# A change to a kernel

A Trainium2 kernel in raw Bass. Each change is traced through the code before it is run; then its result is given, and at the end why.

## The inputs

From the reference program:

~~~python
kernel_name = 'mk_flamingo_gated_d1_seqx_r2_9a1a53'
~~~

The reference program's inputs, by name, type and shape:

~~~text
x: float32 [8, 512, 512]
ctx_1024: float32 [8, 512, 512]
g_xattn: float32 [1]
g_ffn: float32 [1]
L0_xattn_w_sim: float32 [1536]
L0_xattn_b_sim: float32 [1]
L0_xattn_W_qv: float32 [2048, 512]
L0_xattn_b_qv: float32 [512]
L0_ffn_Wq: float32 [512, 512]
L0_ffn_Wk: float32 [512, 512]
L0_ffn_Ws: float32 [512, 40]
L0_ffn_Wd: float32 [512, 40]
L0_ffn_Wv: float32 [5, 512, 64]
L0_ffn_Wo: float32 [5, 64, 512]
~~~

## The kernel

This version passes the check below. Parts that the changes do not touch are left out, as marked.

~~~python
from contextlib import ExitStack
import concourse.bass as bass
from concourse import mybir
F32 = mybir.dt.float32
F32R = mybir.dt.float32r
I32 = mybir.dt.int32
BF16 = mybir.dt.bfloat16
ALU = mybir.AluOpType
ACT = mybir.ActivationFunctionType
AX_X = mybir.AxisListType.X
P = 128
EPS = 1e-5
PASSES = ((0, 0), (0, 1), (1, 0))
def mean_rstd(dve, part, stats, size, mean, work, rstd, done, count):
# ... lines 15 to 21 left out
    elif part == 1:
# ... lines 23 to 26 left out
    elif part == 2:
        written(5)
        dve.scalar_tensor_tensor(var, diff, 0.25, var, ALU.mult, ALU.add).then_inc(done, 1)
    elif part == 3:
        written(6)
        dve.tensor_scalar(guess.bitcast(I32), var.bitcast(I32), 1, None, ALU.logical_shift_right).then_inc(done, 1)
    elif part == 4:
# ... lines 34 to 36 left out
    else:
# ... lines 38 to 40 left out
        elif part % 3 == 0:
# ... lines 42 to 46 left out
def cross_attention(nc, x, ctx, ctx_t, g_xattn, w_sim, w_sim_cols, b_sim, w_qv, b_qv, x1, x1_norm):
    B, T, D = x.shape
    NT, ND = T // P, D // P
    assert NT == ND == 4
    with ExitStack() as mem:
# ... lines 52 to 88 left out
        all_stats = sb("all_stats", [P, B * NT, 6])
        all_mean = sb("all_mean", [P, B * NT])
        all_work = sb("all_work", [P, 5, B * NT])
# ... lines 92 to 128 left out
        all_stats_done = sem("all_stats_done")
# ... lines 130 to 179 left out
        def _(sp):
# ... lines 181 to 222 left out
            with sp.Fori(0, B - 2) as b:
                next_loads(b, True)
            next_loads(B - 2, False)
            for t in range(NT):
                store(B - 1, t)
            sp.wait_ge(x1_stored, B * NT * 16)
        @block.gpsimd
        def _(pool):
# ... lines 231 to 257 left out
            with pool.Fori(0, B - 1) as b:
                rest(b)
                ctx_lo(b + 1)
            rest(B - 1)
        @block.scalar
        def _(act):
# ... lines 264 to 325 left out
            with act.Fori(0, B - 1) as b:
# ... lines 327 to 332 left out
        def _(dve):
# ... lines 334 to 365 left out
            def front(b, first):
# ... lines 367 to 371 left out
                if not first:
                    residual(b - 1, 0)
                    residual(b - 1, 1)
                    x1_row_stats(b - 1, 0)
# ... lines 376 to 378 left out
                    scaled_e(b, k, first)
                    if k >= 1:
                        scaled_e_lo(b, k - 1)
                scaled_e_lo(b, ND - 1)
                if not first:
                    x1_row_stats(b - 1, 1)
            def row_max(b, t):
                dve.wait_ge(s_ready, b * NT + t + 1)
                dve.tensor_reduce(nmax[:, t:t + 1], ps_s[:, t % 2, :], AX_X, ALU.max, negate=True).then_inc(
                    nmax_ready, 1)
            def normalise(b, t):
                dve.wait_ge(a_exp, b * NT + t + 1)
                dve.reciprocal(rden[:, t:t + 1], den[:, t:t + 1]).then_inc(rden_ready, 1)
                dve.wait_ge(rden_ready, b * NT + t + 1)
                dve.tensor_scalar(a_sb[:, t % 2, :], a_sb[:, t % 2, :], rden[:, t:t + 1], None,
                                  ALU.mult).then_inc(a_ready, 1)
            def probs_lo(b, t):
                dve.wait_ge(at_hi, b * NT + t + 1)
                dve.tensor_tensor(a_t2[:, 1, :, t * P:(t + 1) * P], ps_t[:],
                                  a_t2[:, 0, :, t * P:(t + 1) * P].bitcast(F32), ALU.subtract).then_inc(at_lo, 1)
            def softmax(b, first):
                for t in range(NT):
                    row_max(b, t)
                    normalise(b, t)
                    if t == NT - 1:
                        dve.wait_ge(nmax_ready, b * NT + NT)
                        dve.scalar_tensor_tensor(mtot[:], nmax[:], -1.0, ew1[:], ALU.mult, ALU.add).then_inc(b_dve, 1)
                    probs_lo(b, t)
                    if t == 0 and not first:
                        residual(b - 1, 2)
                    if t == 1 and not first:
                        x1_row_stats(b - 1, 2)
                dve.wait_ge(b_dve, b * 6 + 1)
                dve.reduce_max(pmax[:], mtot[:], AX_X).then_inc(b_dve, 1)
                if not first:
                    residual(b - 1, NT - 1)
            def attended(b, first, more):
                if not first:
                    x1_row_stats(b - 1, NT - 1)
                if more:
                    row_stats(b + 1)
                    for part in range(2):
                        root(b + 1, part)
                for k in range(ND):
                    dve.wait_ge(ht_hi, b * ND + k + 1)
                    dve.tensor_tensor(tmp[:, k, :], ps_h[:, k % 2, :], e_t[:, k, :], ALU.mult).then_inc(eh_ready, 1)
                    dve.tensor_tensor(h_t2[:, 1, k, :], ps_h[:, k % 2, :], h_t2[:, 0, k, :].bitcast(F32),
                                      ALU.subtract).then_inc(ht_lo, 1)
                    if k == 0:
                        dve.wait_ge(b_pe, b * 4 + 1)
                        dve.tensor_reduce(gmax[:], ps_b[0:1, 0:P], AX_X, ALU.max, negate=True).then_inc(b_dve, 1)
                    elif k == 1:
                        dve.wait_ge(b_pe, b * 4 + 2)
                        dve.tensor_copy(ngmax[:], ps_b[:, 0:1]).then_inc(b_dve, 1)
                    elif k == 2:
                        dve.wait_ge(b_pe, b * 4 + 3)
                        dve.reciprocal(rtot[:], ps_b[:, 0:1]).then_inc(b_dve, 1)
                        dve.wait_ge(b_dve, b * 6 + 5)
                        dve.tensor_scalar(batt[:], bexp[:], rtot[:, 0:1], None, ALU.mult).then_inc(b_dve, 1)
                    if more:
                        for part in range(2 + 3 * k, 5 + 3 * k):
                            root(b + 1, part)
                dve.wait_ge(b_pe, b * 4 + 4)
                for k in range(ND):
                    if k >= 2:
                        dve.wait_ge(hc_ready, b * ND + k - 1)
                    dve.tensor_tensor_reduce(out=junk[:, k % 2, :], in0=e_t[:, k, :], in1=ps_b[:], scale=1.0, scalar=0.0,
                                             op0=ALU.mult, op1=ALU.add, accum_out=hc[:, k:k + 1]).then_inc(hc_ready, 1)
                dve.wait_ge(wraw_loaded, 2 * 16)
                for k in range(ND):
                    dve.wait_ge(hc_ready, b * ND + k + 1)
                    dve.wait_ge(eh_lo, b * ND + k + 1)
                    dve.scalar_tensor_tensor(tmp[:, k, :], wc_raw[:, k, :], hc[:, k:k + 1], we_raw[:, k, :],
                                             ALU.mult, ALU.add).then_inc(wec_ready, 1)
                if not first:
                    keep_stats(b - 1)
                if more:
                    normalise_x(b + 1, 0)
                    normalise_x(b + 1, 1)
            def residual(b, t):
                if t == 0:
                    dve.wait_ge(xb_ready, b + 1)
# ... lines 461 to 468 stand in the diff
            def keep_stats(b):
                dve.wait_ge(x1_stats_done, b * NT + NT)
                dve.tensor_scalar(all_stats[:, bass.ds(b * NT, NT), :], x1_stats[:], 1.0, None,
                                  ALU.mult).then_inc(all_stats_done, 1)
            row_stats(0)
            for part in range(ROOT_PARTS):
                root(0, part)
            dve.wait_ge(const_loaded, 5 * 16)
            normalise_x(0, 0)
            normalise_x(0, 1)
            front(0, True)
            dve.wait_ge(gate_ready, 1)
            dve.tensor_scalar(bias_row[:], bias_row[:], gate[:, 0:1], None, ALU.mult).then_inc(bias_ready, 1)
            softmax(0, True)
            attended(0, True, True)
            with dve.Fori(0, B - 2) as b:
                front(b + 1, False)
                softmax(b + 1, False)
                attended(b + 1, False, True)
            front(B - 1, False)
            softmax(B - 1, False)
            attended(B - 1, False, False)
            for t in range(NT):
                residual(B - 1, t)
            for t in range(NT):
                x1_row_stats(B - 1, t)
            keep_stats(B - 1)
            dve.wait_ge(all_stats_done, B)
            all_rstd = x1_norm[:, 0]
            for part in range(ROOT_PARTS):
                mean_rstd(dve, part, all_stats[:], D, all_mean[:], all_work[:], all_rstd, x1_newton, 0)
            dve.wait_ge(x1_newton, ROOT_STEPS)
            dve.scalar_tensor_tensor(x1_norm[:, 1], all_mean[:], -1.0, all_rstd, ALU.mult,
                                     ALU.mult).then_inc(x1_newton, 1)
            dve.wait_ge(x1_newton, ROOT_STEPS + 1)
        @block.tensor
        def _(pe):
            pe.wait_ge(ident_ready, 3)
            def product(out, left, right, start, stop):
                n = 0
                for k in range(ND):
                    for l, r in PASSES:
                        n += 1
                        last = pe.matmul(out, left(l, k), right(r, k), start=start and n == 1,
                                         stop=stop and n == ND * len(PASSES))
                return last
            def turn_e(b, t):
                pe.wait_ge(e_ready, b * NT + t + 1)
                if t:
                    pe.wait_ge(et_copied, b * NT + t)
                for k in range(ND):
                    last = pe.transpose(ps_t[:, k, :], e_sb[:, t % 2, k * P:(k + 1) * P], ident[:])
                last.then_inc(et_ps, 1)
            def scores(b, t):
                if t == 0:
                    pe.wait_ge(es_lo, b * ND + ND)
                    pe.wait_ge(ct_lo, b * ND + ND)
                if t >= 2:
                    pe.wait_ge(a_exp, b * NT + t - 1)
                product(ps_s[:, t % 2, :], lambda l, k: es_t2[:, l, k, t * P:(t + 1) * P],
                        lambda r, k: c_t2[:, r, k, :], True, True).then_inc(s_ready, 1)
            def turn_a(b, t):
                pe.wait_ge(a_ready, b * NT + t + 1)
                if t == 0:
                    pe.wait_ge(et_copied, b * NT + NT)
                else:
                    pe.wait_ge(at_lo, b * NT + t)
                for k in range(NT):
                    last = pe.transpose(ps_t[:, k, :], a_sb[:, t % 2, k * P:(k + 1) * P], ident[:])
                last.then_inc(at_ps, 1)
            def attend(b, k):
                if k == 0:
                    pe.wait_ge(at_lo, b * NT + NT)
                    pe.wait_ge(c_lo, b * NT + NT)
                if k >= 2:
                    pe.wait_ge(ht_lo, b * ND + k - 1)
                product(ps_h[:, k % 2, :], lambda l, j: c_2[:, l, j, k * P:(k + 1) * P],
                        lambda r, j: a_t2[:, r, j, :], True, True).then_inc(ht_ps, 1)
            def row_weights(b, step):
                if step == 0:
                    pe.wait_ge(b_dve, b * 6 + 2)
                    pe.transpose(ps_b[0:1, 0:P], pmax[:], ident[:]).then_inc(b_pe, 1)
                elif step == 1:
                    pe.wait_ge(b_dve, b * 6 + 3)
                    pe.matmul(ps_b[:, 0:1], ones[0:1, :], gmax[:], start=True, stop=True).then_inc(b_pe, 1)
                elif step == 2:
# ... lines 555 to 562 left out
            def feats(b, t, part):
# ... lines 564 to 571 left out
                elif part == 1:
# ... lines 573 to 591 left out
            def softmax(b, first):
                scores(b, 0)
                for t in range(NT):
                    if not first:
                        feats(b - 1, *LAST_FEATS[t])
                    elif t + 1 < NT:
# ... lines 598 to 604 left out
            with pe.Fori(0, B - 1) as b:
                first_feats(b, True)
                softmax(b + 1, False)
            first_feats(B - 1, False)
            for t, part in LAST_FEATS:
                feats(B - 1, t, part)
def expert_attention(nc, x1, x1_norm, g_ffn, wq, wk, w_vsd, wo, out):
    B, T, D = x1.shape
    NT, ND = T // P, D // P
    H, DH = 8, 64
    NV = wo.shape[0]
    E = NV // DH
    NL = H * E
    NX = NV + 2 * NL
    PAIRS = H // 2
    KZ = -(-NV // P)
    SCALE = float(DH) ** -0.5
    assert NT == ND == 4 and 2 * DH == P and w_vsd.shape[1] == NX and wq.shape[1] == D and H * DH == D
    SHARED = KZ * P - NV
    def tile_at(k):
        return min(k * P, NV - P)
    STEPS = H * NT
    LAG = 2
    SPLIT_LAG = LAG + 1
    PV_AT = [NT + LAG + 1, NT + LAG + 2, NT + LAG + 3, NT + LAG + 3]
    SUM_AT = PV_AT[-1] + 1
    TURN_O_AT = SUM_AT + NT + 3
    PAIR = 2 * NT
    PARTS = 2
    VALUE_AT = [5, 12, 18, 23]
    TURN_Z_AT = TURN_O_AT + PAIR * (PAIRS - 1) + 4
    PLAN = {-11: [("turn_y", 0, 0), ("turn_y", 1, 0)], -10: [("turn_y", 2, 0), ("turn_y", 3, 0)]}
    Q_AT = [(-6, -6), (2, 2), (6, 7), (18, 18)]
    K_AT = [(-2, -2), (3, 4), (8, 10), (19, 20)]
    EXPERTS_AT = [-9, -8, -5, -4]
    for p in range(PAIRS):
        PLAN.setdefault(TURN_O_AT + PAIR * p, []).append(("turn_o", p, 0))
        for part in range(PARTS):
            PLAN.setdefault(Q_AT[p][part], []).append(("q", p, part))
            PLAN.setdefault(K_AT[p][part], []).append(("k", p, part))
    for t in range(NT):
        PLAN.setdefault(EXPERTS_AT[t], []).append(("experts", t, 0))
        PLAN.setdefault(TURN_Z_AT + 1 + t, []).append(("result", t, 0))
    PLAN[TURN_Z_AT] = [("turn_z", k, 0) for k in range(KZ)]
    NORMALISE_AT = min(PLAN) - 2
    GATES_AT = EXPERTS_AT[-1] + 1
    CUT = 21
    EARLY = CUT - 2
    assert CUT - STEPS <= min(PLAN) and EARLY - STEPS <= NORMALISE_AT
    assert max(PLAN) < CUT + STEPS and max(PLAN) + 1 < EARLY + STEPS
    RING = 3
    ORDER = []
    for n in range(CUT, CUT + STEPS):
        for what in PLAN.get(n, []) + PLAN.get(n - STEPS, []):
            if what[2] == 0:
                ORDER.append(what[:2])
    assert len(ORDER) % RING == 0 and all(n < CUT for what in ORDER[-RING:] for n in PLAN if what + (0,) in PLAN[n])
    def bank_of(what):
        return ORDER.index(what) % RING
    def ended(n):
        return [what[:2] for what in PLAN.get(n, []) if what[0] not in "qk" or what[2] == PARTS - 1]
    with ExitStack() as mem:
# ... lines 667 to 676 left out
        wo2 = sb("wo2", [P, 2, KZ, D], F32R)
# ... lines 678 to 682 left out
        xv = sb("xv", [P, NT, E, DH])
        logits = sb("logits", [P, 2, NT * H, E])
        beaten = sb("beaten", [P, 2 * NT * H, E, E], BF16)
        rank = logits[:].rearrange("p s g e -> p (s g) e")
        pick = sb("pick", [P, 2, NT, H, E])
        sig = sb("sig", [P, NT * H, E])
        coef = sb("coef", [P, H, NT, E])
# ... lines 690 to 698 left out
        z_tmp = sb("z_tmp", [P, NT, E, DH])
        z_t2 = sb("z_t2", [P, 2, KZ, T], F32R)
        x_res = sb("x_res", [P, NT, D])
        norm = sb("norm", [P, 2, NT])
        nmax = sb("nmax_2", [P, STEPS])
        den = sb("den_2", [P, H, NT])
        rden = sb("rden_2", [P, H, NT])
# ... lines 706 to 716 left out
        w_loaded = {name: [sem(f"{name}_loaded{k}") for k in range(KZ if name == "wo" else ND)]
# ... lines 718 to 767 left out
        WEIGHT_TILES = [(name, k) for name in ("wq", "wk", "wx", "wo") for k in range(KZ if name == "wo" else ND)]
        def of(dram, b):
            return dram[bass.ds(b, 1)].rearrange("o p t d -> (o p) t d")
        def own_rows(name, k):
            return slice(SHARED if (name, k) == ("wo", KZ - 1) else 0, P)
# ... lines 773 to 776 left out
        def passing(name, k):
            turn = WEIGHT_TILES.index((name, k)) % len(PASS)
# ... lines 779 to 785 left out
        COMPARISONS = 2 * (E - 1)
        V_STEPS = 2 * E - 1
# ... lines 788 to 790 left out
        Z_STEPS = 2 * H - 1
        def mix_product(eng, done, tiles, b, h):
            p, a = h // 2, h % 2
            zv = z[:, tiles, :].rearrange("p t (e k) -> p t e k", e=E)
            if a == 0:
                eng.wait_ge(attn_ready, b * PAIRS + p + 1)
            eng.wait_ge(coef_ready, b * PAIRS + p + 1)
            if h:
                eng.wait_ge(done, b * Z_STEPS + 2 * h - 1)
            shape = [P, tiles.stop - tiles.start, E, DH]
            eng.tensor_tensor(z_tmp[:, tiles] if h else zv, attn[:, tiles, a, :].unsqueeze(2).broadcast_to(shape),
                              coef[:, h, tiles, :].unsqueeze(3).broadcast_to(shape), ALU.mult).then_inc(done, 1)
        def mix_sum(eng, done, tiles, b, h):
            if h:
                zv = z[:, tiles, :].rearrange("p t (e k) -> p t e k", e=E)
# ... lines 806 to 811 left out
        def _(sp):
# ... lines 813 to 816 left out
            def spread_q(b, p):
                sp.wait_ge(q_lo, b * PAIRS + p + 1)
# ... lines 819 to 853 left out
            with sp.Fori(0, B - 2) as b:
                steady(b, True)
            steady(B - 2, False)
            spread_q(B - 1, 3)
            store(B - 1)
            sp.wait_ge(out_stored, B * NT * 16)
        @block.gpsimd
        def _(pool):
            pool.memset(ident[:], 0.0).then_inc(cleared, 1)
            pool.memset(beaten[:], 0.0).then_inc(cleared, 1)
            pool.memset(wo2[0:SHARED, :, KZ - 1, :].bitcast(F32), 0.0).then_inc(cleared, 1)
# ... lines 865 to 870 left out
            def mix_values(b, p, first=False):
                count = (b * PAIRS + p) * V_STEPS
# ... lines 873 to 875 left out
                if p >= 2 or not first:
                    pool.wait_ge(v_lo, b * PAIRS + p - 1)
                acc = v_acc[:, p % 2]
                shape = [P, NT, 2, DH]
                for e in range(E):
# ... lines 881 to 893 left out
            with pool.Fori(0, B - 1) as b:
# ... lines 895 to 902 left out
            mix_values(B - 1, 3)
            for p in range(PAIRS):
                mix_pair(B - 1, p)
        @block.scalar
        def _(act):
# ... lines 908 to 912 left out
            def normalise(b):
                act.wait_ge(norm_ready, b + 1)
                act.wait_ge(x1_loaded, b * 16 + 16)
                for t in (2, 3):
                    act.activation(stage[:, t, :], stage[:, t, :], ACT.Identity, bias=norm[:, 1, t:t + 1],
                                   scale=norm[:, 0, t:t + 1]).then_inc(y_act, 1)
            def scores_exp(b, n, first):
                act.wait_ge(nmax_ready, b * STEPS + n + 1)
                if n >= 2 or not first:
                    act.wait_ge(pt_ps, b * STEPS + n - 1)
                act.activation(probs[:, n % 2, :], ps_s[:, n % 2, :], ACT.Exp, bias=nmax[:, n:n + 1],
                               accum_out=den[:, n // NT, n % NT:n % NT + 1]).then_inc(p_exp, 1)
            def probs_hi(b, n, first):
                h, t = n // NT, n % NT
                act.wait_ge(pt_ps, b * STEPS + n + 1)
                if t == 0 and (h >= 2 or not first):
                    act.wait_ge(o_ps, b * H + h - 1)
                act.activation(pt2[:, h % 2, 0, :, t * P:(t + 1) * P], ps_p[:, n % 2], ACT.Copy).then_inc(pt_hi, 1)
            def value_hi(b, p, first):
                act.wait_ge(v_steps, (b * PAIRS + p + 1) * V_STEPS)
                if p >= 2 or not first:
                    act.wait_ge(o_ps, b * H + 2 * p - 2)
                act.activation(pair_values(p, 0), v_acc[:, p % 2], ACT.Copy).then_inc(v_hi, 1)
            def out_half(b, h, first):
                act.wait_ge(o_ps, b * H + h + 1)
                if h or not first:
                    act.wait_ge(o_ready, b * H + h)
                act.activation(o_tmp[DH:P, :], ps_o[0:DH, :], ACT.Copy).then_inc(o_half, 1)
            def part_hi(b, name, n, first):
                ps = ps_r[:, bank_of((name, n)), :]
                if name == "turn_y":
                    act.wait_ge(yt_ps, b * NT + n + 1)
                    if n == 0 and not first:
                        act.wait_ge(k_ps, b * PAIRS)
                    act.activation(y_t2[:, 0, :, n * P:(n + 1) * P], ps.rearrange("p (k t) -> p k t", k=ND),
                                   ACT.Copy).then_inc(yt_hi, 1)
                elif name == "experts":
                    act.wait_ge(ex_ps, b * NT + n + 1)
                    if n == 0 and not first:
                        act.wait_ge(v_steps, b * PAIRS * V_STEPS)
                        act.wait_ge(mask_ready, b)
                    act.activation(logits[:, :, n * H:(n + 1) * H, :],
                                   ps[:, NV:NX].rearrange("p (s h e) -> p s h e", s=2, h=H),
                                   ACT.Copy).then_inc(logits_ready, 1)
                    act.activation(xv[:, n], ps[:, 0:NV].rearrange("p (e k) -> p e k", e=E),
                                   ACT.Copy).then_inc(xv_ready, 1)
                elif name == "q":
                    act.wait_ge(q_ps, b * PAIRS + n + 1)
                    if n:
                        act.wait_ge(q_spread[(n - 1) % 2], b * (PAIRS * 32) + ((n - 1) // 2 + 1) * 64)
                    elif not first:
                        act.wait_ge(q_spread[1], b * (PAIRS * 32))
                    act.activation(q_nat[:, 0, :], ps, ACT.Copy, scale=SCALE).then_inc(q_hi, 1)
                elif name == "k":
                    act.wait_ge(k_ps, b * PAIRS + n + 1)
# ... lines 968 to 970 left out
                elif name == "turn_o":
                    act.wait_ge(to_ps, b * PAIRS + n + 1)
# ... lines 973 to 977 left out
                elif name == "turn_z":
                    act.wait_ge(zt_ps, b * KZ + n + 1)
                    act.activation(z_t2[:, 0, n, :], ps, ACT.Copy).then_inc(zt_hi, 1)
            def step(b, n, first=False):
                for h in range(H):
                    if n == NT * h + SUM_AT:
                        out_half(b, h, first)
                if 0 <= n - SPLIT_LAG < STEPS:
                    probs_hi(b, n - SPLIT_LAG, first)
                if 0 <= n < STEPS:
                    scores_exp(b, n, first)
                for name, i in ended(n - 1):
                    if name != "turn_z":
                        part_hi(b, name, i, first)
                if n == TURN_Z_AT:
                    for k in range(KZ):
                        part_hi(b, "turn_z", k, first)
                if n in VALUE_AT:
                    value_hi(b, VALUE_AT.index(n), first)
                if n == NORMALISE_AT:
                    normalise(b)
                if n == GATES_AT:
                    act.wait_ge(logits_ready, b * NT + NT)
                    act.activation(sig[:], logits[:, 0], ACT.Exp, scale=-1.0).then_inc(sig_exp, 1)
            for n in range(EARLY - STEPS, EARLY):
                step(0, n, True)
            with act.Fori(0, B - 1) as b:
                for n in range(EARLY, EARLY + STEPS):
                    step(b, n)
                    step(b + 1, n - STEPS)
            for n in range(EARLY, EARLY + STEPS):
                step(B - 1, n)
        @block.vector
        def _(dve):
            def take_norm(b):
                if not (isinstance(b, int) and b == 0):
                    dve.wait_ge(y_act, b * 2)
                dve.tensor_scalar(norm[:], x1_norm[:, :, bass.ds(b * NT, NT)], 1.0, None, ALU.mult).then_inc(norm_ready, 1)
            def normalise(b):
                dve.wait_ge(norm_ready, b + 1)
                dve.wait_ge(x1_loaded, b * 16 + 16)
                for t in (0, 1):
                    dve.tensor_scalar(stage[:, t, :], stage[:, t, :], norm[:, 0, t:t + 1], norm[:, 1, t:t + 1], ALU.mult,
                                      ALU.add).then_inc(y_dve, 1)
            def row_max(b, n):
                dve.wait_ge(s_ready, b * STEPS + n + 1)
                dve.tensor_reduce(nmax[:, n:n + 1], ps_s[:, n % 2, :], AX_X, ALU.max, negate=True).then_inc(nmax_ready, 1)
            def probs_lo(b, n):
                h, t = n // NT, n % NT
                dve.wait_ge(pt_hi, b * STEPS + n + 1)
                dve.tensor_tensor(pt2[:, h % 2, 1, :, t * P:(t + 1) * P], ps_p[:, n % 2],
                                  pt2[:, h % 2, 0, :, t * P:(t + 1) * P].bitcast(F32), ALU.subtract).then_inc(pt_lo, 1)
            def value_lo(b, p):
                dve.wait_ge(v_hi, b * PAIRS + p + 1)
                dve.tensor_tensor(pair_values(p, 1), v_acc[:, p % 2], pair_values(p, 0).bitcast(F32),
                                  ALU.subtract).then_inc(v_lo, 1)
            def out_sum(b, h, first):
                p, a = h // 2, h % 2
                dve.wait_ge(o_half, b * H + h + 1)
                if a == 0 and (p or not first):
                    dve.wait_ge(to_ps, b * PAIRS + p)
                dve.tensor_tensor(o_t[head_rows(a), :], ps_o[DH:P, :], o_tmp[DH:P, :], ALU.add).then_inc(o_ready, 1)
            def row_sums(b, p):
                dve.wait_ge(p_exp, b * STEPS + PAIR * p + PAIR)
                heads = slice(2 * p, 2 * p + 2)
                dve.reciprocal(rden[:, heads, :], den[:, heads, :]).then_inc(rden_ready, 1)
            def coefficients(b, p):
                heads = slice(2 * p, 2 * p + 2)
                dve.wait_ge(rden_ready, b * PAIRS + p + 1)
                if p == 0:
                    dve.wait_ge(mask_ready, b + 1)
                dve.tensor_tensor(coef[:, heads], pick[:, 1, :, heads, :].rearrange("p t h e -> p h t e"),
                                  rden[:, heads, :].unsqueeze(3).broadcast_to([P, 2, NT, E]),
                                  ALU.mult).then_inc(coef_ready, 1)
            def part_lo(b, name, n):
                ps = ps_r[:, bank_of((name, n)), :]
                if name == "turn_y":
                    cols = slice(n * P, (n + 1) * P)
                    dve.wait_ge(yt_hi, b * NT + n + 1)
                    dve.tensor_tensor(y_t2[:, 1, :, cols], ps.rearrange("p (k t) -> p k t", k=ND),
                                      y_t2[:, 0, :, cols].bitcast(F32), ALU.subtract).then_inc(yt_lo, 1)
                elif name == "q":
                    dve.wait_ge(q_hi, b * PAIRS + n + 1)
                    dve.scalar_tensor_tensor(q_nat[:, 1, :], ps, SCALE, q_nat[:, 0, :].bitcast(F32), ALU.mult,
                                             ALU.subtract).then_inc(q_lo, 1)
                elif name == "k":
                    for a in range(2):
                        own, other = head_rows(a), head_rows(1 - a)
                        dve.wait_ge(k_hi, b * H + 2 * n + a + 1)
                        dve.tensor_tensor(k_st[other, n % 2, a, :], ps[own, :], k_st[own, n % 2, a, :].bitcast(F32),
                                          ALU.subtract).then_inc(k_lo, 1)
                elif name == "turn_z":
                    dve.wait_ge(zt_hi, b * KZ + n + 1)
                    dve.tensor_tensor(z_t2[:, 1, n, :], ps, z_t2[:, 0, n, :].bitcast(F32),
                                      ALU.subtract).then_inc(zt_lo, 1)
                elif name == "result":
                    if n == 0:
                        dve.wait_ge(xres_loaded, b * 16 + 16)
                        dve.wait_ge(gate_ready, 1)
                    dve.wait_ge(res_ps, b * NT + n + 1)
                    dve.scalar_tensor_tensor(x_res[:, n, :], ps, gate[:, 0:1], x_res[:, n, :],
                                             ALU.mult, ALU.add).then_inc(out_ready, 1)
            def compare(b, experts):
                dve.wait_ge(logits_ready, b * NT + NT)
                flat = logits[:].rearrange("p s g e -> p (s g) e")
                groups = 2 * NT * H
                for k in experts:
                    for others, before in ((slice(k + 1, E), ALU.is_gt), (slice(0, k), ALU.is_ge)):
                        if others.stop > others.start:
                            dve.tensor_tensor(beaten[:, :, k, others], flat[:, :, others],
                                              flat[:, :, k:k + 1].broadcast_to([P, groups, others.stop - others.start]),
                                              before).then_inc(compared, 1)
            def count_better(b):
                dve.wait_ge(sig_exp, b + 1)
                dve.tensor_scalar(sig[:], sig[:], 1.0, None, ALU.add).then_inc(gates, 1)
                dve.wait_ge(compared, (b + 1) * COMPARISONS)
                dve.tensor_reduce(rank, beaten[:], AX_X, ALU.add).then_inc(gates, 1)
            def route_values(b, first):
                dve.wait_ge(gates, b * 3 + 1)
                dve.reciprocal(sig[:], sig[:]).then_inc(gates, 1)
                if not first:
                    dve.wait_ge(v_steps, b * PAIRS * V_STEPS)
                dve.wait_ge(gates, b * 3 + 3)
                dve.scalar_tensor_tensor(pick[:, 0].rearrange("p t h e -> p (t h) e"), rank[:, 0:NT * H], 1.5, sig[:],
                                         ALU.is_lt, ALU.mult).then_inc(pick_ready, 1)
            def route_out(b, first):
                if not first:
# ... lines 1105 to 1145 stand in the diff
                    if (n, place) == (PAIR * p + PAIR, 0):
                        row_sums(b, p)
                    if (n, place) == (PAIR * p + PAIR, 2):
                        coefficients(b, p)
                    for (step_at, place_at), mix, h in zip(MIX_LAST if p == PAIRS - 1 else MIX_PLACES,
                                                           (mix_product, mix_sum) * 2, (0, 0, 1, 1)):
                        if (n, place) == (at + step_at, place_at):
                            mix(dve, z_dve, slice(0, vector_tiles(p)), b, 2 * p + h)
            MIX_PLACES = [(2, 0), (2, 2), (3, 1), (4, 0)]
# ... lines 1155 to 1171 stand in the diff
            def wait_read(b, what):
                name, n = what
                if name == "turn_y":
                    pe.wait_ge(yt_lo, b * NT + n + 1)
                elif name == "experts":
                    pe.wait_ge(logits_ready, b * NT + n + 1)
                    pe.wait_ge(xv_ready, b * NT + n + 1)
                elif name == "q":
                    pe.wait_ge(q_lo, b * PAIRS + n + 1)
                elif name == "k":
                    pe.wait_ge(k_lo, b * H + 2 * n + 2)
                elif name == "turn_o":
                    pe.wait_ge(attn_ready, b * PAIRS + n + 1)
                elif name == "turn_z":
                    pe.wait_ge(zt_lo, b * KZ + n + 1)
                else:
                    pe.wait_ge(out_ready, b * NT + n + 1)
            AHEAD = {what[:2] for n in PLAN if n < CUT for what in PLAN[n]}
            def wait_bank(b, what, first, last):
                place = ORDER.index(what) - RING
                while True:
                    before = ORDER[place]
                    offset = (before in AHEAD) - (what in AHEAD) - (place < 0)
                    if not (first and offset < 0) and not (last and offset > 0):
                        wait_read(b + offset, before)
                        return
                    place -= RING
                    if first and place < 0:
                        return
            def shared_part(b, name, n, part, first, last):
                ps = ps_r[:, bank_of((name, n)), :]
                if part == 0:
                    wait_bank(b, (name, n), first, last)
                if name == "turn_y":
                    pe.wait_ge(*((y_dve, b * 2 + n + 1) if n < 2 else (y_act, b * 2 + n - 1)))
                    for k in range(ND):
                        end = pe.transpose(ps[:, k * P:(k + 1) * P], stage[:, n, k * P:(k + 1) * P], ident[:])
                    end.then_inc(yt_ps, 1)
                elif name in "qk":
                    if part == 0:
                        pe.wait_ge(yt_lo, b * NT + NT)
                        if first:
                            pe.wait_ge(w_lo["w" + name], ND)
                    w2 = wq2 if name == "q" else wk2
                    every = [(k, l, r) for k in range(ND) for l, r in PASSES]
                    size = len(every) // PARTS
                    for m in range(part * size, part * size + size):
                        k, l, r = every[m]
                        end = pe.matmul(ps, w2[:, l, k, n * P:(n + 1) * P], y_t2[:, r, k, :], start=m == 0,
                                        stop=m == len(every) - 1)
                    if part == PARTS - 1:
                        end.then_inc(q_ps if name == "q" else k_ps, 1)
                elif name == "experts":
                    pe.wait_ge(yt_lo, b * NT + n + 1)
                    if first:
                        pe.wait_ge(w_lo["wx"], ND)
                    every = [(k, l, r) for k in range(ND) for l, r in PASSES]
                    for m, (k, l, r) in enumerate(every):
                        end = pe.matmul(ps[:, 0:NX], y_t2[:, l, k, n * P:(n + 1) * P], wx2[:, r, k, :], start=m == 0,
                                        stop=m == len(every) - 1)
                    end.then_inc(ex_ps, 1)
                elif name == "turn_o":
                    pe.wait_ge(o_ready, b * H + 2 * n + 2)
                    for t in range(NT):
                        end = pe.transpose(ps[:, t * P:(t + 1) * P], o_t[:, t * P:(t + 1) * P], ident[:])
                    end.then_inc(to_ps, 1)
                elif name == "turn_z":
                    if n == 0:
                        pe.wait_ge(z_dve, (b + 1) * Z_STEPS)
                        pe.wait_ge(z_pool, (b + 1) * Z_STEPS)
                    for t in range(NT):
                        end = pe.transpose(ps[:, t * P:(t + 1) * P], z[:, t, tile_at(n):tile_at(n) + P], ident[:])
                    end.then_inc(zt_ps, 1)
                else:
                    if n == 0:
                        pe.wait_ge(zt_lo, b * KZ + KZ)
                        pe.wait_ge(w_lo["wo"], KZ)
                    every = [(k, l, r) for k in range(KZ) for l, r in PASSES]
# ... lines 1250 to 1253 left out
            def scores(b, n, first):
                h, t = n // NT, n % NT
                slot, a = h // 2 % 2, h % 2
                if n % PAIR == 0:
                    pe.wait_ge(q_spread[slot], b * (PAIRS * 32) + (h // 4 + 1) * 64)
                    pe.wait_ge(k_lo, b * H + h + 2)
                if n >= 2 or not first:
                    pe.wait_ge(p_exp, b * STEPS + n - 1)
# ... lines 1262 to 1265 left out
            def turn_probs(b, n, first):
                pe.wait_ge(p_exp, b * STEPS + n + 1)
                if n >= 2 or not first:
                    pe.wait_ge(pt_lo, b * STEPS + n - 1)
# ... lines 1270 to 1272 left out
            def values(b, h, k, first):
                if k == 0:
                    pe.wait_ge(pt_lo, b * STEPS + NT * h + NT)
                    pe.wait_ge(v_lo, b * PAIRS + h // 2 + 1)
                    if h or not first:
                        pe.wait_ge(o_ready, b * H + h)
# ... lines 1279 to 1283 left out
            def step(b, n, first=False, last=False):
                if 0 <= n < STEPS:
                    scores(b, n, first)
                if 0 <= n - LAG < STEPS:
                    turn_probs(b, n - LAG, first)
                for h in range(H):
                    for k in range(NT):
                        if n == NT * h + PV_AT[k]:
                            values(b, h, k, first)
                for name, i, part in PLAN.get(n, []):
                    shared_part(b, name, i, part, first, last)
            for n in range(CUT - STEPS, CUT):
                step(0, n, first=True)
            with pe.Fori(0, B - 1) as b:
                for n in range(CUT, CUT + STEPS):
                    step(b, n)
                    step(b + 1, n - STEPS)
            for n in range(CUT, CUT + STEPS):
                step(B - 1, n, last=True)
def program(nc, x, ctx, ctx_t, g_xattn, g_ffn, w_sim, w_sim_cols, b_sim, w_qv, b_qv, wq, wk, w_vsd, wo, x1, out):
    B, T, _ = x.shape
    with nc.sbuf_tensor("x1_norm", [P, 2, B * T // P], F32) as x1_norm:
        cross_attention(nc, x, ctx, ctx_t, g_xattn, w_sim, w_sim_cols, b_sim, w_qv, b_qv, x1, x1_norm)
        expert_attention(nc, x1, x1_norm, g_ffn, wq, wk, w_vsd, wo, out)
def kernel(x, ctx_1024, g_xattn, g_ffn, L0_xattn_w_sim, L0_xattn_b_sim, L0_xattn_W_qv, L0_xattn_b_qv,
# ... lines 1309 to 1314 left out
    D = x.shape[2]
# ... lines 1316 to 1339 left out
    x1 = nc.dram_tensor("x1_dram", x.shape, F32, kind="Internal").ap()
# ... lines 1341 to 1343 left out
~~~

## The check

Each version is built for the chip and then run in the instruction-level simulator with its race detector on. The run must end, and the outputs must be finite and agree with the reference within bounds. A version can fail by a data race, a semaphore race, a deadlock, NaN or inf, wrong values, a read of memory that it has not written, or a refusal by the build. The simulator fills memory that was never written with NaN and refuses most reads of bytes that still belong to an earlier tile.

## Change 1, to the kernel above

~~~diff
--- before.py
+++ after.py
@@ -461,8 +461,8 @@
                 dve.wait_ge(feat_ps, b * NT + t + 1)
                 dve.scalar_tensor_tensor(x_sb[:, t, :], ps_f[:, t % 2, :], gate[:, 0:1], x_sb[:, t, :],
                                          ALU.mult, ALU.add).then_inc(x1_ready, 1)
-            def x1_row_stats(b, t):
-                if t == 0 and not (isinstance(b, int) and b == 0):
+            def x1_row_stats(b, t, first=False):
+                if t == 0 and not first:
                     dve.wait_ge(all_stats_done, b)
                 dve.wait_ge(x1_ready, b * NT + t + 1)
                 dve.bn_stats(x1_stats[:, t, :], x_sb[:, t, :]).then_inc(x1_stats_done, 1)
@@ -1105,41 +1105,40 @@
                     dve.wait_ge(coef_ready, b * PAIRS)
                 dve.tensor_scalar(pick[:, 1].rearrange("p t h e -> p (t h) e"), rank[:, NT * H:], 1.5, None,
                                   ALU.is_lt).then_inc(mask_ready, 1)
-            def step(b, n, first=False):
-                if 0 <= n < STEPS:
-                    row_max(b, n)
-                spread(b, n, 0)
-                if n == NORMALISE_AT:
-                    take_norm(b)
-                if 0 <= n - SPLIT_LAG < STEPS:
-                    probs_lo(b, n - SPLIT_LAG)
-                for h in range(H):
-                    if n == NT * h + SUM_AT:
-                        out_sum(b, h, first)
-                spread(b, n, 1)
-                for p in range(PAIRS):
-                    if ("q", p) in ended(n - 1 if p == 0 else n - 2):
-                        part_lo(b, "q", p)
-                if n == TURN_Z_AT:
-                    for k in range(KZ):
-                        part_lo(b, "turn_z", k)
-                if n - 1 in VALUE_AT:
-                    value_lo(b, VALUE_AT.index(n - 1))
-                for name, i in ended(n - 1):
-                    if name in ("turn_y", "k", "result"):
-                        part_lo(b, name, i)
-                if n == GATES_AT:
-                    compare(b, range(0, E // 2))
-                if n == GATES_AT + 1:
-                    compare(b, range(E // 2, E))
-                if n == -1:
-                    count_better(b)
-                if n == 0:
-                    route_values(b, first)
-                    route_out(b, first)
-                if n == NORMALISE_AT:
-                    normalise(b)
-                spread(b, n, 2)
+            def step(b, n, part, first=False):
+                spread(b, n, part)
+                if part == 0:
+                    if n == NORMALISE_AT:
+                        take_norm(b)
+                    if 0 <= n - SPLIT_LAG < STEPS:
+                        probs_lo(b, n - SPLIT_LAG)
+                    for h in range(H):
+                        if n == NT * h + SUM_AT:
+                            out_sum(b, h, first)
+                elif part == 1:
+                    for p in range(PAIRS):
+                        for what in "qk":
+                            if (what, p) in ended(n - 1 if p == 0 else n - 2):
+                                part_lo(b, what, p)
+                    if n == TURN_Z_AT:
+                        for k in range(KZ):
+                            part_lo(b, "turn_z", k)
+                    if n - 1 in VALUE_AT:
+                        value_lo(b, VALUE_AT.index(n - 1))
+                    for name, i in ended(n - 1):
+                        if name in ("turn_y", "result"):
+                            part_lo(b, name, i)
+                    if n == GATES_AT:
+                        compare(b, range(0, E // 2))
+                    if n == GATES_AT + 1:
+                        compare(b, range(E // 2, E))
+                    if n == -1:
+                        count_better(b)
+                    if n == 0:
+                        route_values(b, first)
+                        route_out(b, first)
+                    if n == NORMALISE_AT:
+                        normalise(b)
             def spread(b, n, place):
                 for p in range(PAIRS):
                     at = PAIR * p + TURN_O_AT
@@ -1155,17 +1154,25 @@
             MIX_LAST = [(1, 2), (2, 0), (2, 2), (3, 0)]
             dve.wait_ge(cleared, 3)
             for n in range(EARLY - STEPS, EARLY):
-                step(0, n, True)
+                if n >= 0:
+                    row_max(0, n)
+                for part in range(3):
+                    step(0, n, part, True)
                 if n == NORMALISE_AT:
                     for name, k in WEIGHT_TILES:
                         if name in ("wx", "wo"):
                             take_weight_lo(dve, name, k)
             with dve.Fori(0, B - 1) as b:
                 for n in range(EARLY, EARLY + STEPS):
-                    step(b, n)
-                    step(b + 1, n - STEPS)
+                    row_max(*((b, n) if n < STEPS else (b + 1, n - STEPS)))
+                    for part in range(3):
+                        step(b, n, part)
+                        step(b + 1, n - STEPS, part)
             for n in range(EARLY, EARLY + STEPS):
-                step(B - 1, n)
+                if n < STEPS:
+                    row_max(B - 1, n)
+                for part in range(3):
+                    step(B - 1, n, part)
         @block.tensor
         def _(pe):
             pe.wait_ge(ident_ready, 1)
~~~

### Trace

1. The diff in order.
 - Hunk 1: `x1_row_stats` takes `first=False`. The guard on `dve.wait_ge(all_stats_done, b)` becomes `t == 0 and not first`. It touches `x1_stats` and `all_stats_done`.
 - Hunk 2: the vector queue's `step(b, n)` is cut into `step(b, n, part)`. Each part begins with `spread(b, n, part)`. Part 0 has `take_norm`, `probs_lo`, `out_sum`. Part 1 has the q, k, turn_z, value, turn_y and result splits, the comparisons, `count_better`, `route_values`, `route_out` and `normalise`. Part 2 has `spread` only. The k split moves to one step later for p >= 1. It touches `k_lo`, `ps_r`, `k_st`, `pick`, `coef`, `coef_ready`, `mask_ready`.
 - Hunk 3: `row_max` is hoisted to the head of each step. In the `Fori`, parts of `step(b, n, part)` and `step(b + 1, n - STEPS, part)` alternate. It touches `nmax`, `ps_s` and every semaphore named above.

2. Hunk 1. Does the new guard add a wait that cannot be met? No printed call passes `first`. In the `Fori(0, B - 2)` the argument is `b + 1 - 1`, a loop value, so the old guard emitted the same wait. The printed calls with a Python integer use B-2 (`front(B - 1, ...)`) and B-1 (the tail). The old guard suppressed the wait only when that integer was 0, where the new wait is for a value of 0, already true. `keep_stats(b - 1)` is issued before the next batch's `x1_row_stats(b, 0)`, so the count reaches b. Closed.

3. Constants for the second phase. NT=4, H=8, STEPS=32, PAIR=8, TURN_O_AT=17, TURN_Z_AT=41+4=45, SUM_AT=10, CUT=21, EARLY=19, NORMALISE_AT=-13, GATES_AT=-3. The assertion `len(ORDER) % RING == 0` has 24+KZ entries, so KZ is a multiple of 3; NX must fit the 512-column bank, which gives KZ=3 and 27 entries.
 ORDER is y0 y1 y2 y3 ex0 ex1 o1 q0 ex2 ex3 k0 o2 q1 k1 q2 k2 o3 z0 z1 z2 r0 r1 r2 r3 o0 q3 k3.

4. The delayed k split. Do scores or a bank reuse need `k_lo` too early?
 - k1 ends at 4, is split at 6, and is needed by scores at 8.
 - k2 ends at 10, is split at 12, and is needed at 16.
 - k3 ends at 20, is split at 22, and is needed at 24.
 - Banks: o3 (step 41) needs k1, split at merged step 38. z1 (45) needs k2, split at 44.
 - y2 of the next batch, at merged step 22, needs k3, split at step 22 part 1 of batch b. Before that split the vector queue needs `row_max(b, 22)`, whose scores precede y2 on TensorE. It also needs `probs_lo(b, 19)` and `out_sum(b, 3)`, whose sources were issued by TensorE at step 21. `k_hi` for k3 comes at ACT step 21. So y2 is released. y3 then needs y0's split, in `step(b + 1, -10, 1)`, and y0 was issued at 21. No cycle here.

5. The hoisted `row_max`. For n=32 and up it waits for `scores(b + 1, n - 32)`, which TensorE issues after its own `step(b, n)`. Does that TensorE step need something the vector queue now issues later?
 - `turn_probs(b, n - 2)` needs `probs_lo(n - 4)`, issued at step n-1.
 - `values(b, h, 0)` at 4h+7 needs `probs_lo(4h+3)` at 4h+6 and `out_sum(h-1)` at 4h+6.
 - turn_o p at 8p+17 needs `out_sum(2p+1)` at 8p+14.
 - The turn_z transposes at 45 need the last vector mix, at 41+3=44 place 0.
 - r0 at 46 needs the turn_z splits of step 45.
 Every need lies in an earlier step, so the hoist closes.

6. The interleaving. At which merged steps does the b+1 half depend on something in a later part of the b half? Candidates are the part 1 actions of batch b+1 against `spread(b, n, 2)`.
 - `compare(b + 1, ...)` at n=29 and 30 waits `logits_ready`, an ACT count. `count_better(b + 1)` at n=31 waits `sig_exp` and `compared`, and `compared` was completed in step 30. Nothing in a later part is needed.
 - `route_values(b + 1, False)` and `route_out(b + 1, False)` run when `n - STEPS == 0`, so at n=32 in part 1.

7. Step n=32 in `spread(b, 32, place)`. For p=3, `PAIR * p + PAIR` is 32. `if (n, place) == (PAIR * p + PAIR, 0): row_sums(b, p)` gives `row_sums(b, 3)` in part 0. `if (n, place) == (PAIR * p + PAIR, 2): coefficients(b, p)` gives `coefficients(b, 3)` in part 2. That call reads `pick[:, 1]` of batch b and ends with `.then_inc(coef_ready, 1)`.

8. `route_out(b + 1, False)` contains, under `if not first:`, `dve.wait_ge(coef_ready, b * PAIRS)`. With b+1 this asks for 4(b+1). It protects `pick[:, 1]`, which the following `tensor_scalar` overwrites. Loop trip b=0 by hand:
 - Coefficients of batch 0 for p=0, 1, 2 come at n=8, 16 (prologue) and 24 (loop). After n=31 `coef_ready` is 3.
 - n=32: `row_max(1, 0)`; part 0 of batch 0 with `row_sums(0, 3)`; part 0 of batch 1.
 - Part 1 of batch 0, then part 1 of batch 1: `route_values(1)`, then `route_out(1)` waits `coef_ready >= 4`.
 - The fourth increment is `coefficients(0, 3)`, in `step(0, 32, 2)`, after that wait in the same vector stream.

9. Can another increment raise `coef_ready` to 4? The printed increment is the one in `coefficients`, on the vector engine. Other printed uses, as in `mix_product`, are waits. The passing order makes four per batch consistent with `b * PAIRS + p + 1`, so a further increment would break those waits. Can the vector queue pass the wait? The Trainium skill's TensorE page says ACT/DVE queues are strict FIFO, and the wait stands ahead in the same stream. Before the change all of `step(b, 32)`, place 2 included, came before `step(b + 1, 0)`, so the count was 4 on arrival.

10. Is the wait reached, or does an earlier fault come first? `route_values(1)` waits `v_steps >= PAIRS * V_STEPS`, from batch 0's value mixes. Their source, `pick[:, 0]` of batch 0, was written in the prologue, and the last pair is consumed by `value_hi` at 23, so that wait is met. `gates` reaches 6: two from `count_better(1)` at n=31 and the third from the reciprocal itself. Steps 19 to 31 showed no other cycle, and their relative order changes are guarded by waits. Other engines then stall: `row_max(1, 1)` is never issued, so ACT's `scores_exp(1, 1)` has no `nmax_ready`, and nothing frees the vector queue.

11. Other placements, briefly. `probs_lo` and `out_sum` of the two batches never meet in one step (b ends at 34 and 38; b+1 begins at 35 and 42), so their counts keep order. The epilogue has one batch and is harmless. The prologue passes `first=True`, so the wait is skipped there.

12. Weighing. Hunk 1, the k delay and the hoisted `row_max` close. The interleaving makes the vector queue wait at loop step 32 for its own later `coefficients(b, 3)`. This holds on every schedule in the first loop trip, before any output of batch 0 is complete. The forecast is a deadlock.

Verdict before the run: it deadlocks (chance of passing: 2 in 100).

### Result

The version deadlocked.

~~~text
DeadlockException: Deadlock detected!
simulate(): machine quiescent with 15 timeline(s) still parked — deadlock:
  Core 0: DVE waits for an instruction of its own.
  The program has branches, so an instruction said to be still to come may never run.
  Core 0: DVE is stuck at I-3719 (TensorScalarPtr, kernel.py:1106): coef_ready_2 (Sem224) is 3 and must be >= 4. DVE I-3594 (TensorTensor, kernel.py:1049) adds 1 on each pass of its loop, and DVE is stuck in that loop at I-3719; 5 more instructions would add to it.
  Core 0: PE is stuck at I-4900 (Matmult, kernel.py:1278): pt_lo_2 (Sem217) is 30 and must be >= 31. DVE I-3483 (TensorTensor, kernel.py:1028) adds 1 on each pass of its loop, and DVE is stuck in that loop at I-3719; 47 more instructions would add to it.
  Core 0: SP is stuck at I-2062 (DMACopy, kernel.py:82
~~~

## Trying a fix

Step 8 of the trace found it: `coef_ready_2` is 3 and must be >= 4 at DVE I-3719, the `tensor_scalar` of `route_out(1, False)`; the fourth increment, in `coefficients(0, 3)`, stands behind it. The repair must put `coefficients(b, 3)` first; place 1 does so and keeps the interleaving.

~~~diff
--- before.py
+++ after.py
@@ -1145,5 +1145,5 @@
                     if (n, place) == (PAIR * p + PAIR, 0):
                         row_sums(b, p)
-                    if (n, place) == (PAIR * p + PAIR, 2):
+                    if (n, place) == (PAIR * p + PAIR, 1):
                         coefficients(b, p)
                     for (step_at, place_at), mix, h in zip(MIX_LAST if p == PAIRS - 1 else MIX_PLACES,
~~~

`step(b, 32, 1)` starts with `spread`, so the fourth increment precedes `step(b + 1, 0, 1)` and its wait. `row_sums` stays in part 0 and supplies `rden_ready`. The mixes start later and stay in the b half. The risk is an earlier overwrite of `coef` while the pool reads it; the value splits at steps 6, 13, 19 and 24 likely order that already. A fault hidden beyond step 32 remains possible, but the bank and count order closes. Chance of passing: 87 in 100.

The patched version passed the check.

The run confirms that moving `coefficients` from place 2 to place 1 removes the deadlock and leaves no fault for the check to find; the patched version was not run on a chip. The patch cures the fault. It gives up the later place of all four `coefficients` calls. Calling `route_out` after `spread` in part 2 would also put the increment ahead of the wait; that version was not run. The forecast's "likely" on the pool's reads rests on left-out lines.

## Why change 1 failed

The rule comes from the code: a wait on the vector queue must not stand ahead of the only increment that can meet it on that same queue. The original kernel was protected by issuing the whole of `step(b, n)` before `step(b + 1, n - STEPS)`.

A chip would hang too: the TensorE page of the Trainium skill calls the VectorE queue strict FIFO.

The trace in hindsight. Steps 7 and 8 decided it, and both hold.

Step 9 inferred from printed lines that nothing else increments `coef_ready`; the message agrees, since DVE I-3594 and its 5 more instructions make six, the `coefficients` calls of the loop and the epilogue. Step 4's `k_hi` and step 10's `v_steps` rest partly on left-out lines. Reaching I-3719 settles both for the first trip up to that point.

The failing run did not reach the vector queue's work after that wait. The patched version ran it and passed, so the hoisted `row_max`, the later k splits and the rest of the interleaving show no second deadlock. No run tested hunk 1 alone.

To carry over. When two batches' steps on one engine queue are interleaved part by part, list each wait of the later batch on a count that the earlier batch raises on that queue. Check that the last increment the wait needs is issued before it on that queue, in an earlier merged step or earlier in the same one; in one part, as in the patch, the earlier batch's half comes first.
